# Sharing the regroup DMAs of the expert loop between the SP and Activation queues

A Trainium2 kernel in raw Bass, reviewed for correctness before it was run.

## The reference

~~~python
import numpy as np
import jax
import jax.numpy as jnp
def _softmax(x, axis=-1):
    return jax.nn.softmax(x, axis=axis)
def _gelu(x):
    return jax.nn.gelu(x, approximate=True)
def _silu(x):
    return jax.nn.silu(x)
def _sigmoid(x):
    return jax.nn.sigmoid(x)
def _layernorm(x, axis=-1, eps=1e-05):
    m = jnp.mean(x, axis=axis, keepdims=True)
    v = jnp.var(x, axis=axis, keepdims=True)
    return (x - m) / jnp.sqrt(v + eps)
def _scatter_add(tgt, idx, src, axis=0):
    return tgt.at[idx].add(src)
def _segment_sum(src, seg, n):
    return jax.ops.segment_sum(src, seg, n)
kernel_name = 'mk_decoder_postln_d1_seqx_r4_83625c'
def setup_inputs(seed: int=0):
    np.random.seed(seed)
    _w = jnp.asarray
    def _rec_inputs():
        import jax
        import jax.numpy as jnp
        _rk = jax.random.key(seed)
        x = -0.0002928 + 1 * jax.random.normal(jax.random.fold_in(_rk, 1), (4, 512, 256), jnp.float32)
        _lenS = 512 - jax.random.randint(jax.random.fold_in(_rk, 7), (4,), 0, max(1, 512 // 4) + 1, jnp.int32)
        _lenS2 = 512 - jax.random.randint(jax.random.fold_in(_rk, 8), (4,), 0, max(1, 512 // 4) + 1, jnp.int32)
        _ctx_1024P = jax.random.normal(jax.random.fold_in(_rk, 11), (4, 16, 256), jnp.float32)
        _ctx_1024c = jax.random.dirichlet(jax.random.fold_in(_rk, 511), 0.3 * jnp.ones((16,), jnp.float32), (4, 512))
        _ctx_1024t = jnp.einsum('bsk,bkd->bsd', _ctx_1024c, _ctx_1024P)
        _ctx_1024t = _ctx_1024t * jax.lax.rsqrt(jnp.mean(jnp.square(_ctx_1024t)) + 1e-12) * 0.953939
        ctx_1024 = -1.39393e-06 + 0.999914 * (_ctx_1024t + 0.3 * jax.random.normal(jax.random.fold_in(_rk, 611), (4, 512, 256), jnp.float32))
        return (x, ctx_1024)
    x, ctx_1024 = _rec_inputs()
    def _L0_attn_setup():
        import jax, jax.numpy as jnp
        import numpy as np
        D_MODEL = 256
        D_STATE = 16
        D_CONV = 4
        EXPAND = 2
        D_INNER = EXPAND * D_MODEL
        DT_MIN, DT_MAX = (0.001, 0.1)
        BATCH, SEQ = (4, 512)
        def _silu(v):
            return v * jax.nn.sigmoid(v)
        key = jax.random.key(seed)
        ks = jax.random.split(key, 5)
        x = jax.random.normal(ks[0], (BATCH, SEQ, D_MODEL), jnp.float32)
        W_in = jax.random.normal(ks[1], (2 * D_INNER, D_MODEL), jnp.float32) / np.sqrt(D_MODEL)
        conv_w = jax.random.normal(ks[2], (D_INNER, D_CONV), jnp.float32) / np.sqrt(D_CONV)
        conv_b = jnp.zeros((D_INNER,), jnp.float32)
        W_xproj = jax.random.normal(ks[3], (2 * D_STATE + 1, D_INNER), jnp.float32) / np.sqrt(D_INNER)
        A_log = jnp.log(jnp.arange(1, D_STATE + 1, dtype=jnp.float32))
        D_param = jnp.ones((D_INNER,), jnp.float32)
        W_out = jax.random.normal(ks[4], (D_MODEL, D_INNER), jnp.float32) / np.sqrt(D_INNER)
        return dict(x=x, W_in=W_in, conv_w=conv_w, conv_b=conv_b, W_xproj=W_xproj, A_log=A_log, D_param=D_param, W_out=W_out)
    _L0_attn_all = _L0_attn_setup()
    _L0_attn_in = {k: v for k, v in _L0_attn_all.items() if k in ('W_in', 'conv_w', 'conv_b', 'W_xproj', 'A_log', 'D_param', 'W_out')}
    del _L0_attn_all
    def _L0_xattn_setup():
        import jax, jax.numpy as jnp
        import numpy as np
        EPS_BACKEND = 1e-06
        NORM_EPS = 1e-06
        NUM_HEADS = 4
        def _mlstm_forward(q, k, v, ig_kernel, ig_bias, fg_kernel, fg_bias, outnorm_weight):
            B, S, E = q.shape
            NH = ig_bias.shape[0]
            DH = E // NH
            gate_input = jnp.concatenate([q, k, v], axis=-1)
            igate = gate_input @ ig_kernel + ig_bias
            fgate = gate_input @ fg_kernel + fg_bias
            qh = q.reshape(B, S, NH, DH).transpose(0, 2, 1, 3)
            kh = k.reshape(B, S, NH, DH).transpose(0, 2, 1, 3)
            vh = v.reshape(B, S, NH, DH).transpose(0, 2, 1, 3)
            ig = igate.transpose(0, 2, 1)
            fg = fgate.transpose(0, 2, 1)
            log_fg = jax.nn.log_sigmoid(fg)
            cums = jnp.concatenate([jnp.zeros((B, NH, 1), log_fg.dtype), jnp.cumsum(log_fg, axis=-1)], axis=-1)
            fg_mat = cums[..., :, None] - cums[..., None, :]
            mask = jnp.tril(jnp.ones((S + 1, S + 1), bool))
            fg_mat = jnp.where(mask, fg_mat, -jnp.inf)[..., 1:, 1:]
            log_D = fg_mat + ig[..., None, :]
            max_log_D = jnp.max(log_D, axis=-1, keepdims=True)
            D = jnp.exp(log_D - max_log_D)
            qk = jnp.einsum('bnsd,bntd->bnst', qh, kh) / jnp.sqrt(jnp.float32(DH))
            C = qk * D
            normalizer = jnp.maximum(jnp.abs(C.sum(-1, keepdims=True)), jnp.exp(-max_log_D))
            h = jnp.einsum('bnst,bntd->bnsd', C / (normalizer + EPS_BACKEND), vh)
            h = h.transpose(0, 2, 1, 3)
            mean = h.mean(-1, keepdims=True)
            var = h.var(-1, keepdims=True)
            hn = (h - mean) * jax.lax.rsqrt(var + NORM_EPS) * outnorm_weight
            return hn.reshape(B, S, E)
        key = jax.random.key(seed)
        ks = jax.random.split(key, 8)
        B, S, E, NH = (2, 512, 256, NUM_HEADS)
        DH = E // NH
        q = jax.random.normal(ks[0], (B, S, E), jnp.float32)
        k = jax.random.normal(ks[1], (B, S, E), jnp.float32)
        v = jax.random.normal(ks[2], (B, S, E), jnp.float32)
        ig_kernel = jax.random.normal(ks[3], (3 * E, NH), jnp.float32) * 0.02
        fg_kernel = jax.random.normal(ks[4], (3 * E, NH), jnp.float32) * 0.02
        ig_bias = jax.random.normal(ks[5], (NH,), jnp.float32) * 0.1
        fg_bias = jnp.linspace(3.0, 6.0, NH, dtype=jnp.float32)
        outnorm_weight = jnp.ones((NH, DH), jnp.float32)
        return {'q': q, 'k': k, 'v': v, 'ig_kernel': ig_kernel, 'ig_bias': ig_bias, 'fg_kernel': fg_kernel, 'fg_bias': fg_bias, 'outnorm_weight': outnorm_weight}
    _L0_xattn_all = _L0_xattn_setup()
    _L0_xattn_in = {k: v for k, v in _L0_xattn_all.items() if k in ('ig_kernel', 'ig_bias', 'fg_kernel', 'fg_bias', 'outnorm_weight')}
    del _L0_xattn_all
    def _L0_ffn_setup():
        import jax, jax.numpy as jnp
        import numpy as np
        E = 8
        JITTER = 0.01
        def _sparse_mixer_routing(logits):
            top_vals, top_idx = jax.lax.top_k(logits, 2)
            eidx = jnp.arange(logits.shape[-1])
            def _multiplier(thr, base_logits, idx):
                factor = jnp.maximum(jnp.abs(logits), thr)
                mask = (thr - logits) / factor > 2.0 * JITTER
                probs = jax.nn.softmax(jnp.where(mask, -jnp.inf, base_logits), axis=-1)
                return jnp.take_along_axis(probs, idx, axis=-1)
            mult1 = _multiplier(top_vals[:, :1], logits, top_idx[:, :1])
            scat = jnp.where(eidx[None, :] == top_idx[:, :1], -jnp.inf, logits)
            mult2 = _multiplier(top_vals[:, 1:2], scat, top_idx[:, 1:2])
            return (jnp.concatenate([mult1, mult2], axis=-1), top_idx)
        key = jax.random.key(seed)
        ks = jax.random.split(key, 5)
        H, F = (256, 1024)
        scale = 0.02
        return {'hidden_states': jax.random.normal(ks[0], (1, 512, H), jnp.float32), 'gate_w': jax.random.normal(ks[1], (H, E), jnp.float32) * scale, 'w1': jax.random.normal(ks[2], (E, H, F), jnp.float32) * scale, 'w2': jax.random.normal(ks[3], (E, F, H), jnp.float32) * scale, 'w3': jax.random.normal(ks[4], (E, H, F), jnp.float32) * scale}
    _L0_ffn_all = _L0_ffn_setup()
    _L0_ffn_in = {k: v for k, v in _L0_ffn_all.items() if k in ('gate_w', 'w1', 'w2', 'w3')}
    del _L0_ffn_all
    return {'x': x, 'ctx_1024': ctx_1024, 'L0_attn_W_in': _L0_attn_in['W_in'], 'L0_attn_conv_w': _L0_attn_in['conv_w'], 'L0_attn_conv_b': _L0_attn_in['conv_b'], 'L0_attn_W_xproj': _L0_attn_in['W_xproj'], 'L0_attn_A_log': _L0_attn_in['A_log'], 'L0_attn_D_param': _L0_attn_in['D_param'], 'L0_attn_W_out': _L0_attn_in['W_out'], 'L0_xattn_ig_kernel': _L0_xattn_in['ig_kernel'], 'L0_xattn_ig_bias': _L0_xattn_in['ig_bias'], 'L0_xattn_fg_kernel': _L0_xattn_in['fg_kernel'], 'L0_xattn_fg_bias': _L0_xattn_in['fg_bias'], 'L0_xattn_outnorm_weight': _L0_xattn_in['outnorm_weight'], 'L0_ffn_gate_w': _L0_ffn_in['gate_w'], 'L0_ffn_w1': _L0_ffn_in['w1'], 'L0_ffn_w2': _L0_ffn_in['w2'], 'L0_ffn_w3': _L0_ffn_in['w3']}
def reference(x, ctx_1024, L0_attn_W_in, L0_attn_conv_w, L0_attn_conv_b, L0_attn_W_xproj, L0_attn_A_log, L0_attn_D_param, L0_attn_W_out, L0_xattn_ig_kernel, L0_xattn_ig_bias, L0_xattn_fg_kernel, L0_xattn_fg_bias, L0_xattn_outnorm_weight, L0_ffn_gate_w, L0_ffn_w1, L0_ffn_w2, L0_ffn_w3):
    import jax
    import jax.numpy as jnp
    def _L0_attn_ref(x, W_in, conv_w, conv_b, W_xproj, A_log, D_param, W_out):
        import jax, jax.numpy as jnp
        import numpy as np
        D_MODEL = 256
        D_STATE = 16
        D_CONV = 4
        EXPAND = 2
        D_INNER = EXPAND * D_MODEL
        DT_MIN, DT_MAX = (0.001, 0.1)
        BATCH, SEQ = (4, 512)
        def _silu(v):
            return v * jax.nn.sigmoid(v)
        b, l, d = x.shape
        xz = x @ W_in.T
        x_proj, z = jnp.split(xz, 2, axis=-1)
        xp = jnp.pad(x_proj, ((0, 0), (D_CONV - 1, 0), (0, 0)))
        x_conv = conv_b + sum((xp[:, k:k + l, :] * conv_w[:, k] for k in range(D_CONV)))
        x_conv = _silu(x_conv)
        x_dbl = x_conv @ W_xproj.T
        Bmat = x_dbl[..., :D_STATE]
        Cmat = x_dbl[..., D_STATE:2 * D_STATE]
        dt = jnp.clip(jax.nn.softplus(x_dbl[..., -1]), DT_MIN, DT_MAX)
        A = -jnp.exp(A_log)
        def step(h, inp):
            x_t, dt_t, B_t, C_t = inp
            dt_A = jnp.clip(dt_t[:, None] * A, -20.0, 0.0)
            A_bar = jnp.exp(dt_A)[:, None, :]
            B_bar = jnp.clip(dt_t[:, None] * B_t, -10.0, 10.0)[:, None, :]
            h = jnp.clip(A_bar * h + B_bar * x_t[:, :, None], -100.0, 100.0)
            y_t = jnp.einsum('bds,bs->bd', h, C_t)
            return (h, y_t)
        h0 = jnp.zeros((b, D_INNER, D_STATE), x.dtype)
        xs = (jnp.swapaxes(x_conv, 0, 1), jnp.swapaxes(dt, 0, 1), jnp.swapaxes(Bmat, 0, 1), jnp.swapaxes(Cmat, 0, 1))
        _, ys = jax.lax.scan(step, h0, xs)
        y = jnp.swapaxes(ys, 0, 1)
        y = y * _silu(z) + x_conv * D_param
        return y @ W_out.T
    def _L0_xattn_ref(q, k, v, ig_kernel, ig_bias, fg_kernel, fg_bias, outnorm_weight):
        import jax, jax.numpy as jnp
        import numpy as np
        EPS_BACKEND = 1e-06
        NORM_EPS = 1e-06
        NUM_HEADS = 4
        def _mlstm_forward(q, k, v, ig_kernel, ig_bias, fg_kernel, fg_bias, outnorm_weight):
            B, S, E = q.shape
            NH = ig_bias.shape[0]
            DH = E // NH
            gate_input = jnp.concatenate([q, k, v], axis=-1)
            igate = gate_input @ ig_kernel + ig_bias
            fgate = gate_input @ fg_kernel + fg_bias
            qh = q.reshape(B, S, NH, DH).transpose(0, 2, 1, 3)
            kh = k.reshape(B, S, NH, DH).transpose(0, 2, 1, 3)
            vh = v.reshape(B, S, NH, DH).transpose(0, 2, 1, 3)
            ig = igate.transpose(0, 2, 1)
            fg = fgate.transpose(0, 2, 1)
            log_fg = jax.nn.log_sigmoid(fg)
            cums = jnp.concatenate([jnp.zeros((B, NH, 1), log_fg.dtype), jnp.cumsum(log_fg, axis=-1)], axis=-1)
            fg_mat = cums[..., :, None] - cums[..., None, :]
            mask = jnp.tril(jnp.ones((S + 1, S + 1), bool))
            fg_mat = jnp.where(mask, fg_mat, -jnp.inf)[..., 1:, 1:]
            log_D = fg_mat + ig[..., None, :]
            max_log_D = jnp.max(log_D, axis=-1, keepdims=True)
            D = jnp.exp(log_D - max_log_D)
            qk = jnp.einsum('bnsd,bntd->bnst', qh, kh) / jnp.sqrt(jnp.float32(DH))
            C = qk * D
            normalizer = jnp.maximum(jnp.abs(C.sum(-1, keepdims=True)), jnp.exp(-max_log_D))
            h = jnp.einsum('bnst,bntd->bnsd', C / (normalizer + EPS_BACKEND), vh)
            h = h.transpose(0, 2, 1, 3)
            mean = h.mean(-1, keepdims=True)
            var = h.var(-1, keepdims=True)
            hn = (h - mean) * jax.lax.rsqrt(var + NORM_EPS) * outnorm_weight
            return hn.reshape(B, S, E)
        return _mlstm_forward(q, k, v, ig_kernel, ig_bias, fg_kernel, fg_bias, outnorm_weight)
    def _L0_ffn_ref(hidden_states, gate_w, w1, w2, w3):
        import jax, jax.numpy as jnp
        import numpy as np
        E = 8
        JITTER = 0.01
        def _sparse_mixer_routing(logits):
            top_vals, top_idx = jax.lax.top_k(logits, 2)
            eidx = jnp.arange(logits.shape[-1])
            def _multiplier(thr, base_logits, idx):
                factor = jnp.maximum(jnp.abs(logits), thr)
                mask = (thr - logits) / factor > 2.0 * JITTER
                probs = jax.nn.softmax(jnp.where(mask, -jnp.inf, base_logits), axis=-1)
                return jnp.take_along_axis(probs, idx, axis=-1)
            mult1 = _multiplier(top_vals[:, :1], logits, top_idx[:, :1])
            scat = jnp.where(eidx[None, :] == top_idx[:, :1], -jnp.inf, logits)
            mult2 = _multiplier(top_vals[:, 1:2], scat, top_idx[:, 1:2])
            return (jnp.concatenate([mult1, mult2], axis=-1), top_idx)
        B, S, H = hidden_states.shape
        x = hidden_states.reshape(-1, H)
        logits = x @ gate_w
        mult, sel = _sparse_mixer_routing(logits)
        w = jnp.sum(mult[:, :, None] * (sel[:, :, None] == jnp.arange(E)[None, None, :]), axis=1)
        h = jax.nn.silu(jnp.einsum('th,ehf->etf', x, w1)) * jnp.einsum('th,ehf->etf', x, w3)
        out = jnp.einsum('etf,efh,te->th', h, w2, w)
        return out.reshape(B, S, H)
    x = _layernorm(x + _L0_attn_ref(x, L0_attn_W_in, L0_attn_conv_w, L0_attn_conv_b, L0_attn_W_xproj, L0_attn_A_log, L0_attn_D_param, L0_attn_W_out), axis=-1)
    x = _layernorm(x + _L0_xattn_ref(x, ctx_1024, ctx_1024, L0_xattn_ig_kernel, L0_xattn_ig_bias, L0_xattn_fg_kernel, L0_xattn_fg_bias, L0_xattn_outnorm_weight), axis=-1)
    x = _layernorm(x + _L0_ffn_ref(x, L0_ffn_gate_w, L0_ffn_w1, L0_ffn_w2, L0_ffn_w3), axis=-1)
    return x
_drawn_inputs = setup_inputs
def setup_inputs(seed=0):
    import zlib
    import numpy as np
    out = dict(_drawn_inputs(seed))
    spreads = {'L0_attn_conv_b': (0.0, 0.1),
     'L0_attn_D_param': (1.0, 0.2),
     'L0_xattn_outnorm_weight': (1.0, 0.2)}
    factors = {}
    for name, (base, spread) in spreads.items():
        noise = np.random.default_rng([zlib.crc32(name.encode()), seed]).standard_normal(out[name].shape)
        drawn = base * np.exp(spread * noise) if base else spread * noise
        out[name] = jnp.asarray(drawn.astype(out[name].dtype))
    for name, factor in factors.items():
        out[name] = (out[name] * factor).astype(out[name].dtype)
    return out
~~~

## The kernel before

This version passed the check below.

Parts that the change does not touch are left out, as marked.

~~~python
from contextlib import ExitStack
import concourse.bass as bass
from concourse import mybir
F32 = mybir.dt.float32
F32R = mybir.dt.float32r
BF16 = mybir.dt.bfloat16
I32 = mybir.dt.int32
ALU = mybir.AluOpType
ACT = mybir.ActivationFunctionType
AX_X = mybir.AxisListType.X
RMAX = bass.bass_isa.ReduceOp.max
P = 128
B, S, D = 4, 512, 256
T = B * S
NQ = S // P
NT = T // P
KD = D // P
DI = 2 * D
NJ = DI // P
NS, NSP = 16, 32
TAPS = 4
NX = 2 * NS + 1
CH = 32
NC = P // CH
H = 4
DH = D // H
DV = DH + 1
E, F = 8, 1024
HALF = F // 2
NB = 48
REGION = T + P
ROW = D + 4
WCOLS = 2 * KD * F + (F // P) * D
SURE = 2 * T // P // 2
DT_MIN, DT_MAX = 0.001, 0.1
CLIP = 100.0
JITTER2 = 0.02
BIG = 3.0e38
HORNER = 10
GATES_LAST = (B - 1) * NJ
UNITS = tuple((NQ * b, NQ) for b in range(B - 1)) + ((NT - NQ, NQ - 1), (NT - 1, 1))
TURN_AT = {NQ * (b + 2): b for b in range(B - 2)}
LOGITS_AT = {i + 1: b for i, b in TURN_AT.items()}
RANK_AT = {i + 2: b for i, b in TURN_AT.items()}
KEEP = 4
ENDS = ((0, 2), (2, 4), (6, 4), (10, 4), (14, 2))
LO_PARTS = 12
LONG = 2
BUSY = (4, 6, 4, 6)
WARM = (8, 3, 3, 6)
CBUFS = 6
KW_POOL = 3
EARLY = 2 * NQ
LEAD = 3 * NQ
STATE_LIMIT, DECAY_LIMIT = 99.0, 80.0
def decoder_kernel(nc, x, xT, ctx, ctxT, w_inT, conv_w, conv_b, w_xT, a_log, d_param, w_outT, gate_k, gate_b,
                   outnorm, router_w, w_exp, out):
    slots = nc.dram_tensor("slots", [(E * REGION) + P, ROW], F32).ap()
    total = nc.dram_tensor("total", [T + P, D], F32).ap()
    yscan = nc.dram_tensor("scan_out", [P, B, NJ, S], F32).ap()
    coef = nc.dram_tensor("scan_coef", [S, 3 * B * NS], F32).ap()
    with ExitStack() as stack:
        def sb(name, cols, dt=F32):
            return stack.enter_context(nc.sbuf_tensor(name, [P, cols], dt))
        def sem(name):
            return stack.enter_context(nc.semaphore(name))
# ... lines 67 to 69 left out
        with ExitStack() as early:
            region1, region2, region3, region4 = (
                early.enter_context(nc.sbuf_tensor(f"region{k + 1}", [P, n], F32))[:, :] for k, n in enumerate((n1, n2, n3, n4)))
        with nc.sbuf_tensor("under_wstage", [P, n1 + n2 + n3], F32), nc.sbuf_tensor("wstage", [P, WCOLS], F32) as raw:
# ... lines 74 to 104 left out
        behind = carve(region2, at, (P,))
        ediff = carve(region2, at, (NC - 1, NT, NS))
        la = carve(region2, at, (NT, 4 * NS))
        ra = carve(region2, at, (NT, 4 * NS))
# ... lines 109 to 172 left out
        rest = sb("rest", P)
        since = sb("since", (NC - 1) * P)
        gkpad = since[:, 0:2 * KD * NSP].rearrange("p (k n) -> p k n", k=2 * KD)
        before16 = sb("before16", P, BF16)
# ... lines 177 to 179 left out
        notfirst, lastpart = sb("notfirst", 1), sb("lastpart", 1)
        mask_la = sb("mask_la", NC - 1)
        mask_ra = sb("mask_ra", NC - 1)
        eid = sb("eid", E)
        eoff = sb("eoff", E)
# ... lines 185 to 238 left out
        at, flat = [0], xcol.rearrange("p k t -> p (k t)")
        hgrp = carve(flat, at, (2, NC, 2 * 4, CH))
        hmid = carve(flat, at, (2, NC, 2 * 4, CH))
        hend = hmid[:, 0].rearrange("p a c r -> p (a c r)").rearrange("p (u n) -> p u n", u=2)
        assert at[0] <= KD * T
        at = [0]
# ... lines 245 to 279 left out
        bank = [stack.enter_context(nc.psum_tensor(f"bank{k}", [P, 512], F32)) for k in range(8)]
# ... lines 281 to 355 left out
        WPARTS = 6
        WPART = WCOLS // WPARTS
        ACT_PART = 2 * WCOLS // 3
        UP_PART = ACT_PART // 2
# ... lines 360 to 388 left out
        w_loaded, w_hi, w_ready, w_again, w_step = (sem(n) for n in ("w_loaded", "w_hi", "w_ready", "w_again", "w_step"))
        w_lo, w_part, w_rest, pool_gate, act_gate, sp_gate = (sem(n) for n in (
            "w_lo", "w_part", "w_rest", "pool_gate", "act_gate", "sp_gate"))
        w_up_loaded, w_down_loaded, w_low_up = (sem(n) for n in ("w_up_loaded", "w_down_loaded", "w_low_up"))
        xg_loaded = [sem(f"xg{s}_loaded") for s in range(2)]
        meta_kept = sem("meta_kept")
        grouped = [sem(f"h{s}_grouped") for s in range(2)]
        (xg_turned, xgh_done, xgT_done, meta_step, meta_done, up_done, sil_done, mid_done, turned, hTh_done, hTl_done, down_done,
         rid_done, yout_done) = (sem(n) for n in (
             "xg_turned", "xgh_done", "xgT_done", "meta_step", "meta_done", "up_done", "silu_done", "mid_done", "h_turned",
             "hTh_done", "hTl_done", "down_done", "rid_done", "yout_done"))
        y_sent = [sem(f"y{s}_sent") for s in range(2)]
        total_set = sem("total_set")
        slots_cleared, first_loaded, first_silu, first_high = (sem(n) for n in (
# ... lines 403 to 426 left out
        def _(sp):
# ... lines 428 to 440 left out
            sp.dma_start(wxT[:, :, 0:NX], w_xT.rearrange("(j p) n -> p j n", p=P)).then_inc(ld_conv, 16)
            for b in range(1, B):
                input_of(b)
            sp.dma_start(xtok[:, :, 0:D], x.rearrange("(i p) d -> p i d", p=P)).then_inc(ld_x, 16)
            sp.dma_start(woutT, w_outT.rearrange("(j p) d -> p j d", p=P)).then_inc(ld_x, 16)
            sp.dma_start(dpar[:, :], d_param).then_inc(ld_small, 16)
            sp.dma_start(alog[:, :], a_log.partition_broadcast(P)).then_inc(ld_small, 16)
            sp.dma_start(gk, gate_k.rearrange("(k p) g -> p k g", p=P)).then_inc(ld_small, 16)
            sp.dma_start(gb[:, :], gate_b.partition_broadcast(P)).then_inc(ld_small, 16)
            sp.dma_start(onw[:, :], outnorm.partition_broadcast(P)).then_inc(ld_small, 16)
            sp.dma_start(rw, router_w.rearrange("(k p) e -> p k e", p=P)).then_inc(ld_small, 16)
            sp.wait_ge(consts_done, 1)
            sp.dma_start(total[T:T + P, :], padrow[:, 0:D]).then_inc(total_set, 16)
            for e in range(E + 1):
                n = REGION // P if e < E else 1
                sp.dma_start(slots[e * REGION:e * REGION + n * P, :].rearrange("(n p) c -> p n c", p=P),
                             bc(padrow[:, :], 1, [P, n, ROW])).then_inc(slots_cleared, 16)
            sp.wait_ge(scan_checked, 1)
            for item in (("laT", 0), ("laT", 1), ("raT", 0), ("raT", 1)):
                wait_filled(sp, item)
            wait_drained(sp, "cumD")
            sp.dma_start(ctxc, ctxT.rearrange("(k p) t -> p k t", p=P)).then_inc(ld_ctx, 16)
            for h in range(H):
                sp.dma_start(vaug[:, :, h, 0:DH], ctx.rearrange("(i p) (h d) -> h p i d", p=P, h=H)[h]).then_inc(ld_ctx, 16)
            for b in range(B):
                for o in range(2):
                    wait_filled(sp, ("o", b, o))
            def residual(u):
                first, n = UNITS[u]
                sp.wait_ge(x2_done, u + 1)
                sp.dma_start(total[first * P:(first + n) * P, :].rearrange("(i p) d -> p i d", p=P),
                             xtok[:, first:first + n, 0:D]).then_inc(total_set, 16)
            sp.dma_start(wstage, w_exp[0]).then_inc(w_loaded, 16)
            for u in range(2):
                residual(u)
            sp.wait_ge(w_ready, 1)
            sp.dma_start(wstage, w_exp[1]).then_inc(w_loaded, 16)
            for u in range(2, len(UNITS)):
                residual(u)
            sp.wait_ge(scattered, 16 * 2 * EARLY)
            sp.dma_start(fxg, slots[0:P, :]).then_inc(first_loaded, 16)
            sp.wait_ge(scattered, 16 * 2 * LEAD)
            sp.dma_start(xg[:, 0], slots[P:2 * P, :]).then_inc(xg_loaded[0], 16)
            sp.wait_ge(tables_done, 1)
            npair = sp.value_load(tab_n[0:1, 0:1], min_val=SURE, max_val=NB // 2)
            slot = sp.value_load(tab_slot[0:1, 1:2], min_val=0, max_val=E * REGION)
            sp.wait_ge(last_scattered, 16 * 2 * (NT - LEAD))
            sp.dma_start(xg[:, 1], slots[bass.ds(slot, P), :]).then_inc(xg_loaded[1], 16)
            sp.wait_ge(events_done, 1)
            events = sp.value_load(tab_n[0:1, 2:3], min_val=2, max_val=E)
            def regroup(g, s):
                if not isinstance(g, int) or g >= 2:
                    sp.wait_ge(turned, 2 * g - 2)
                    sp.sem_inc(sp_gate, 1)
                sp.wait_ge(mid_done, 2 * g + 2)
                for c in range(NC):
                    sp.dma_start(hgrp[CH * c:CH * (c + 1), s].rearrange("p a q r -> p (a q r)"),
                                 hmid[:, s, c].rearrange("p q r -> p (q r)")).then_inc(grouped[s], 16)
            def expert_of(n):
                return sp.value_load(tab_ev[0:1, bass.ds(n, 1)], min_val=0, max_val=E - 1)
            def load_up(e, half):
                part = slice(half * UP_PART, (half + 1) * UP_PART)
                sp.dma_start(wstage[:, part], w_exp[bass.ds(e, 1)].squeeze(0)[:, part]).then_inc(w_up_loaded, 16)
            def load_down(e):
                sp.dma_start(wstage[:, ACT_PART:], w_exp[bass.ds(e, 1)].squeeze(0)[:, ACT_PART:]).then_inc(w_down_loaded, 16)
            def event_of(g):
                return sp.value_load(tab_event[0:1, bass.ds(g, 1)], min_val=1, max_val=E - 1)
            def load_ahead(g):
                begun = sp.value_load(tab_load[0:1, bass.ds(g, 1)], min_val=0, max_val=7)
                far = not isinstance(g, int) or g > 3
                with sp.If(begun > 0):
                    for n in range(2 if far else 1):
                        with sp.If((begun & (1 << n)) > 0):
                            event = event_of(g - (n + 1))
                            e = expert_of(event + 2)
                            sp.wait_ge(w_low_up, 2 * event + n)
                            load_up(e, n)
                    if far:
                        with sp.If((begun & 4) > 0):
                            event = event_of(g - 3)
                            e = expert_of(event + 2)
                            sp.wait_ge(w_ready, event + 2)
                            load_down(e)
            sp.wait_ge(y_sent[1], 16)
            regroup(0, 0)
            regroup(1, 1)
            with sp.If(events > 2):
                sp.wait_ge(w_ready, 2)
                e = expert_of(2)
                for half in range(2):
                    load_up(e, half)
            regroup(2, 0)
            with sp.If(events > 2):
                load_down(expert_of(2))
            load_ahead(2)
            def pair(p):
                regroup(2 * p - 1, 1)
                load_ahead(2 * p - 1)
                regroup(2 * p, 0)
                load_ahead(2 * p)
            all_pairs(sp, pair)
            for s in range(2):
                for landed, count in ((xg_loaded[s], 16 * npair + 16), (y_sent[s], 16 * npair + 16 * s)):
                    sp.wait_ge(landed, count)
                    sp.sem_inc(sp_gate, 1)
            def rows_of(t, u):
                first, n = ENDS[u]
                return t[first * P:(first + n) * P, :].rearrange("(i p) d -> p i d", p=P)
            for u, (first, n) in enumerate(ENDS):
                sp.dma_start(ya[:, first:first + n, :], rows_of(total, u)).then_inc(y_back[u], 16)
            for u, (first, n) in enumerate(ENDS):
# ... lines 552 to 554 left out
        def scan_step_by_step(pool):
# ... lines 556 to 577 left out
            with pool.Fori(0, S // per) as it:
# ... lines 579 to 581 left out
                for s in range(per):
# ... lines 583 to 592 left out
                    step(pool.tensor_tensor(fb_h, fb_h, fb_t, ALU.add))
                    pool.sem_inc(fb_gate, 1)
                    step(pool.tensor_scalar(fb_h, fb_h, CLIP, -CLIP, ALU.min, ALU.max))
                    step(pool.tensor_tensor(fb_t, fb_h, bc(c[:, 2], 2, full), ALU.mult))
# ... lines 597 to 599 left out
                    step(pool.tensor_tensor(fb_y[:, :, :, s:s + 1], fb_t[:, :, :, 0:1], fb_t[:, :, :, 1:2], ALU.add))
                pool.sem_inc(fb_gate, 1)
                pool.dma_start(yscan.rearrange("p b j t -> p (b j) t")[:, :, bass.ds(it * per, per)],
                               fb_y.rearrange("p b j t -> p (b j) t")).then_inc(fb_out, 16)
# ... lines 604 to 607 left out
        def _(pool):
# ... lines 609 to 613 left out
            def keep(ap, pattern, base, cm, op=ALU.is_ge, fill=0.0, out=None):
                link(pool.affine_select(out=out if out is not None else ap, in_=ap, pattern=pattern, compare_op=op,
                                        fill=fill, base=base, channel_multiplier=cm))
            link(pool.memset(ident[:, :], 0.0))
# ... lines 618 to 621 left out
            keep(ones[:, :], [[1, P]], 0, -1, out=tri[:, :])
            keep(tri[:, :].rearrange("p (c t) -> p c t", t=CH), [[-CH, NC], [0, CH]], 0, 1,
                 out=tri32[:, :].rearrange("p (c t) -> p c t", t=CH))
            keep(ones[:, :], [[-1, P]], -1, 1, out=behind)
            keep(behind.rearrange("p (c t) -> p c t", t=CH), [[CH, NC], [0, CH]], CH - 1, -1,
                 out=rest[:, :].rearrange("p (c t) -> p c t", t=CH))
            for r in range(NC - 1):
                keep(tri[:, :], [[0, P]], -CH * (r + 1), 1, out=since[:, r * P:(r + 1) * P])
            keep(ones[:, 0:NC - 1], [[-CH, NC - 1]], 0, 1, out=mask_la[:, :])
            keep(mask_la[:, :], [[CH, NC - 1]], CH - 1, -1)
            keep(ones[:, 0:NC - 1], [[-CH, NC - 1]], -CH, 1, out=mask_ra[:, :])
            link(pool.memset(ones16[:, :], 1.0))
            keep(ones16[:, :], [[1, P]], 0, -1, ALU.is_gt, out=before16[:, :])
# ... lines 635 to 663 left out
            with pool.If(pool.value_load(bad[0:1, 0:1], min_val=0, max_val=1) > 0):
                scan_step_by_step(pool)
            pool.sem_inc(scan_checked, 1)
            asked = [0]
            def rsqrt(n, at=0):
# ... lines 669 to 711 left out
            pool.wait_ge(w_lo, WPARTS)
            pool.sem_inc(w_ready, 1)
            rsqrt(NQ * H)
            head_weights(0)
# ... lines 716 to 736 left out
            pool.indirect_dma_start(out=total, out_offset=bass.IndirectOffsetOnAxis(ap=frid[:, 0:1], axis=0),
                                    in_=fyout, in_offset=None, compute_op=ALU.add).then_inc(y_sent[1], 16)
            pool.wait_ge(w_hi, 2)
            pool.wait_ge(events_done, 1)
# ... lines 741 to 746 left out
            with pool.If(e > 1):
# ... lines 748 to 752 left out
                pool.wait_ge(w_step, 2)
            pool.sem_inc(w_low_up, 1)
            pool.sem_inc(w_ready, 1)
            def event_of(g):
                return pool.value_load(tab_event[0:1, bass.ds(g, 1)], min_val=1, max_val=E - 1)
            def next_off(g):
                return pool.value_load(tab_noff[0:1, bass.ds(g, 1)], min_val=0, max_val=max(slot_at))
            def low_up(g):
                event, off = event_of(g), next_off(g)
                pool.wait_ge(w_hi, event + 2)
                pool.sem_inc(pool_gate, 1)
                for half in range(2):
                    part = slice(half * UP_PART, (half + 1) * UP_PART)
                    pool.tensor_tensor(lo_of(off)[:, part], wstage[:, part], hi_of(off).bitcast(F32)[:, part],
                                       ALU.subtract).then_inc(w_low_up, 1)
            def split_down(g):
# ... lines 769 to 771 left out
                pool.wait_ge(down_done, 2 * g)
                pool.sem_inc(pool_gate, 1)
                pool.tensor_tensor(hi_of(off)[:, ACT_PART:], wstage[:, ACT_PART:], bc(zero[:, 0], 1, [P, WCOLS - ACT_PART]),
                                   ALU.add).then_inc(w_rest, 1)
                pool.wait_ge(w_rest, event)
                pool.sem_inc(pool_gate, 1)
                pool.tensor_tensor(lo_of(off)[:, ACT_PART:], wstage[:, ACT_PART:], hi_of(off).bitcast(F32)[:, ACT_PART:],
                                   ALU.subtract).then_inc(w_ready, 1)
            def send_block(g, s):
                pool.wait_ge(y_sent[1 - s], 8 * (g + s) if s else 8 * g + 16)
                pool.wait_ge(yout_done, g + 1)
                pool.sem_inc(pool_gate, 1)
                pool.indirect_dma_start(out=total, out_offset=bass.IndirectOffsetOnAxis(ap=rid[:, s:s + 1], axis=0),
                                        in_=yout[:, s], in_offset=None, compute_op=ALU.add).then_inc(y_sent[s], 16)
            def begins(g):
                return pool.value_load(tab_first[0:1, bass.ds(g, 1)], min_val=0, max_val=1) > 0
            def pair(p):
                for s in range(2):
                    g = 2 * p + s
                    if isinstance(g, int) and g == 0:
                        continue
                    if not isinstance(g, int) or g >= 2:
                        send_block(g - 2, s)
                        with pool.If(begins(g - 1)):
# ... lines 796 to 807 left out
        def _(act):
# ... lines 809 to 878 left out
            with act.If(clipped < 1):
                for j in range(NJ):
                    for b in range(B):
                        wait_filled(act, ("y", b, j))
                        act.sem_inc(y_ready, 1)
            with act.If(clipped > 0):
                for j in range(NJ):
# ... lines 886 to 958 left out
                first, n = UNITS[u]
                act.wait_ge(scale2_done, u + 1)
                for i in range(first, first + n):
                    row = xtok[:, i, 0:D]
                    ins = act.activation(row, row, ACT.Identity, bias=shift2[:, i:i + 1], scale=scale2[:, i:i + 1])
                ins.then_inc(x2_done, 1)
            weigh_keys(0, range(KW_POOL, NQ * (NQ - 1) // 2))
            decays(0)
            states(0)
            for i in range(NT):
                b, c = divmod(i, NQ)
                if i + 1 < NT:
                    decays(i + 1)
                    if c == NQ - 1:
                        states(b + 1)
                if i in RANK_AT:
                    router_exp(RANK_AT[i])
                if i in TURN_AT:
                    norm2_turned(TURN_AT[i])
                if b + 1 < B and c in (1, 2):
                    weigh_keys(b + 1, range(3 * c - 3, 3 * c))
                if b and c == NQ - 1:
                    norm2_apply(b - 1)
            norm2_turned(B - 2)
            for u in range(B - 1, len(UNITS)):
                norm2_apply(u)
            for u in range(B - 1, len(UNITS)):
                norm2_turned(u)
            router_exp(B - 2)
            router_exp(B - 1)
            for u in range(2):
                wait_filled(act, ("f1", u))
                act.activation(fmid[:, u], ps(("f1", u))[:, :], ACT.Silu).then_inc(first_silu, 1)
            for u in range(2):
                wait_filled(act, ("fhT", u))
                act.copy(fhTh[:, u], ps(("fhT", u))[:, :].rearrange("p (c t) -> p c t", t=P)).then_inc(first_high, 1)
            wait_filled(act, ("num", NT - 1))
            act.wait_ge(w_loaded, 32)
            act.copy(hi_of(slot_at[1]), wstage).then_inc(w_hi, 1)
            def slot_of(g):
                return act.value_load(tab_slot[0:1, bass.ds(g, 1)], min_val=0, max_val=E * REGION)
            def load_rows(g, s):
                slot = slot_of(g)
                act.wait_ge(xg_turned, g - 1)
                act.sem_inc(act_gate, 1)
                act.wait_ge(meta_done, g - 1)
                act.dma_start(xg[:, s], slots[bass.ds(slot, P), :]).then_inc(xg_loaded[s], 16)
            def silu(g, u):
                act.wait_ge(up_done, 2 * g + (u + 1))
                act.activation(gsil[:, u], bank[2 * u][:, :], ACT.Silu).then_inc(sil_done, 1)
            def high_turned(g, u):
                act.wait_ge(turned, 2 * g + (u + 1))
                if not isinstance(g, int) or g:
                    act.wait_ge(down_done, 2 * g + (u - 1))
                act.copy(hTh[:, u], bank[4 + u][:, :].rearrange("p (c t) -> p c t", t=P)).then_inc(hTh_done, 1)
            def high_up(g):
                with act.If(act.value_load(tab_first[0:1, bass.ds(g, 1)], min_val=0, max_val=1) > 0):
                    event = act.value_load(tab_event[0:1, bass.ds(g, 1)], min_val=1, max_val=E - 1)
                    off = act.value_load(tab_noff[0:1, bass.ds(g, 1)], min_val=0, max_val=max(slot_at))
                    act.wait_ge(up_done, 2 * g)
                    act.wait_ge(w_up_loaded, 32 * event)
                    act.sem_inc(act_gate, 1)
                    act.copy(hi_of(off)[:, 0:ACT_PART], wstage[:, 0:ACT_PART]).then_inc(w_hi, 1)
            def pair(p):
                for s in range(2):
                    g = 2 * p + s
                    silu(g, 0)
                    if isinstance(g, int) and g == 0:
                        silu(g, 1)
                        act.wait_ge(tables_done, 1)
                        act.wait_ge(scattered, 16 * 2 * LEAD)
                        act.wait_ge(last_scattered, 16 * 2 * (NT - LEAD))
                        load_rows(g + 2, s)
                        wait_filled(act, "fy")
                        act.wait_ge(events_done, 1)
                        continue
                    load_rows(g + 2, s)
                    silu(g, 1)
                    for u in range(2):
                        high_turned(g - 1, u)
                    high_up(g)
            pair(0)
            pair(1)
            all_pairs(act, pair)
            last = (act.value_load(tab_n[0:1, 1:2], min_val=2 * SURE - 2, max_val=NB - 2) + 1)
            for u in range(2):
                act.wait_ge(turned, 2 * last + (u + 1))
                act.copy(endTh[:, u], bank[2 * u][:, :].rearrange("p (c t) -> p c t", t=P)).then_inc(hTh_done, 1)
            for u, (first, n) in enumerate(ENDS):
                act.wait_ge(shift_done, u + 1)
                for k in range(first, first + n):
                    row = ya[:, k, :]
                    ins = act.activation(row, row, ACT.Identity, bias=shift[:, k:k + 1], scale=rsy[:, k:k + 1])
                ins.then_inc(fin_done, 1)
        @block.vector
        def _(dve):
            count = [0]
            def link(ins):
                count[0] += 1
                ins.then_inc(dve_step, 1)
                dve.wait_ge(dve_step, count[0])
            def note(ins, s, value):
                ins.then_inc(s, 1)
                dve.wait_ge(s, value)
            def convolve(n):
                j = n % NJ
                src, dst = ps(("xp", n)), cbuf[:, n % CBUFS]
                dve.wait_ge(tap_done, n + 1)
                for late in range(1, TAPS):
                    k = TAPS - 1 - late
                    ins = dve.scalar_tensor_tensor(dst[:, late:S], src[:, 0:S - late], convw[:, j, k:k + 1], dst[:, late:S],
                                                   ALU.mult, ALU.add)
                    if k:
                        link(ins)
                note(ins, conv_done, n + 1)
                dve.sem_inc(drained[place[("xp", n)][0]], 1)
            def scan_inputs(b):
                wait_filled(dve, ("xd", b))
                drain(("xd", b), dve.tensor_copy(xdbl.rearrange("p (q b) n -> p b q n", b=B)[:, b],
                                                 ps(("xd", b))[:, 0:NQ * NX].rearrange("p (q n) -> p q n", n=NX)))
            def largest_input(b):
                for q in range(NQ):
                    wait_drained(dve, ("xt", NQ * b + q))
                    ins = dve.tensor_reduce(xmax[:, B * q + b:B * q + b + 1], xct(b, q), AX_X, ALU.max,
                                            apply_absolute_value=True)
                return ins
            dve.wait_ge(ld_taps, 16 * 2)
            for n in range(B * NJ):
                convolve(n)
                if n % NJ == 2 and n > NJ:
                    scan_inputs(n // NJ - 1)
                    if n < (B - 1) * NJ:
                        link(largest_input(n // NJ - 1))
            dve.wait_ge(consts_done, 1)
# ... lines 1093 to 1112 left out
            dve.wait_ge(cumexp_done, 2)
            dve.sem_inc(drained[place["cumB"][0]], 1)
            for r in range(NC - 1):
                ins = dve.scalar_tensor_tensor(ra[:, :, r * NS:(r + 1) * NS], ediff[:, r], mask_ra[:, r:r + 1],
                                               cmat, ALU.mult, ALU.mult)
            note(ins, ra_done, 1)
            dve.wait_ge(cumexp_done, 4)
            dve.sem_inc(drained[place["cumC"][0]], 1)
            for r in range(NC - 1):
                ins = dve.scalar_tensor_tensor(la[:, :, r * NS:(r + 1) * NS], la[:, :, 3 * NS:4 * NS], mask_la[:, r:r + 1],
                                               bbar, ALU.mult, ALU.mult)
# ... lines 1124 to 1126 left out
            link(dve.tensor_reduce(guard[:, 1:2], ps("cumA")[:, 0:256], AX_X, ALU.min, negate=True))
            dve.sem_inc(drained[place["cumA"][0]], 1)
            wait_drained(dve, "abT")
            wait_filled(dve, "vbT")
# ... lines 1131 to 1134 left out
            for q in range(NQ - 1):
# ... lines 1136 to 1142 left out
                wait_drained(dve, ("S", q))
            dve.sem_inc(hst_done, 1)
            dve.wait_ge(guard_red, 1)
            link(dve.tensor_scalar(guardall[:, 0:1], guardall[:, 0:1], STATE_LIMIT, None, ALU.is_lt))
# ... lines 1147 to 1166 left out
            def ask(var, add, at=0):
                asked[0] += 1
                n = var.shape[1]
                if isinstance(add, float):
                    ins = dve.tensor_scalar(rsv[:, at:at + n], var, add, None, ALU.add)
                else:
# ... lines 1173 to 1233 left out
            for q in range(1, NQ):
                link(dve.tensor_tensor(lfpre[:, :, q, :], lfpre[:, :, q - 1, :], lf4[:, :, q - 1, :], ALU.add))
            dve.sem_inc(lf_done, 1)
            wait_filled(dve, "cum")
            csum = ps("cum")[:, 0:NT * H].rearrange("p (i h) -> p i h", h=H)
# ... lines 1239 to 1245 left out
            note(dve.tensor_tensor_scan(mrow, ps("aT")[:, :], zero[:, :].to_broadcast([P, S]), -BIG, ALU.max, ALU.add), mrow_done, 1)
            dve.sem_inc(drained[place["aT"][0]], 1)
            note(dve.tensor_tensor(zsel, bc(ident[:, :], 1, [P, NQ, P]), bc(mrow[:, P - 1:S:P], 2, [P, NQ, P]), ALU.mult),
                 z_done, 1)
# ... lines 1250 to 1279 left out
            def weights(i):
# ... lines 1281 to 1284 left out
                for par, item in ((0, ("sA", i)), (1, ("sB", i))):
# ... lines 1286 to 1295 left out
                    else:
                        dve.wait_ge(prob_done, 2 * i + par + 1)
                        dve.sem_inc(drained[place[item][0]], 1)
            def sums_of(i):
                b, c = divmod(i, NQ)
# ... lines 1301 to 1483 left out
            def row_meta(g, s):
# ... lines 1485 to 1492 left out
                chain(dve.tensor_scalar(first, xg[:, s, D + 1:D + 2], eblk[:, bass.ds(g, 1)], None, ALU.is_equal))
                if isinstance(g, int) and g == 0:
                    trash = padrow[:, D:D + 1]
                    link(dve.tensor_scalar(m[:, 5:6], xg[:, s, D:D + 1], trash, leading[:, 0:1], ALU.subtract, ALU.mult))
# ... lines 1497 to 1567 left out
            def keep_meta(g, s):
                dve.wait_ge(meta_done, g + 1)
                if not isinstance(g, int) or g >= 2:
                    dve.wait_ge(yout_done, g - 1)
                dve.tensor_copy(kept[:, s], meta[:, s, 3:5]).then_inc(meta_kept, 1)
            def middle(g, s, u):
                dve.wait_ge(sil_done, 2 * g + (u + 1))
                by_part = "p (c a r) -> p c a r"
                dve.tensor_tensor(hmid[:, s, :, 4 * u:4 * u + 4].rearrange("p a c r -> p c a r"),
                                  gsil[:, u].rearrange(by_part, a=NC, r=CH),
                                  bank[2 * u + 1][:, :].rearrange(by_part, a=NC, r=CH), ALU.mult).then_inc(mid_done, 1)
            def turn(g, s, u):
                if u == 0:
                    dve.wait_ge(grouped[s], 32 * (g - s) + 64)
                if not isinstance(g, int) or g:
                    dve.wait_ge(hTl_done, 2 * g + (u - 1))
                dve.transpose(bank[4 + u][:, :].rearrange("p (c r a) -> p c a r", a=NC, r=CH),
                              hgrp[:, s, :, 4 * u:4 * u + 4].rearrange("p a c r -> p c a r")).then_inc(turned, 1)
            def low_turned(g, u, turned_in, high, low):
                dve.wait_ge(hTh_done, 2 * g + (u + 1))
                dve.tensor_tensor(low[:, u], turned_in[:, :].rearrange("p (c t) -> p c t", t=P), high[:, u].bitcast(F32),
                                  ALU.subtract).then_inc(hTl_done, 1)
            def weigh(g, s):
                dve.wait_ge(meta_kept, g + 1)
                if not isinstance(g, int) or g >= 2:
                    dve.wait_ge(y_sent[s], 8 * (g - s) + 16 * s)
                dve.tensor_copy(rid[:, s:s + 1], kept[:, s, 0:1]).then_inc(rid_done, 1)
                dve.wait_ge(rid_done, g + 1)
                dve.wait_ge(down_done, 2 * g + 2)
                dve.tensor_scalar(yout[:, s], bank[6][:, 0:D], kept[:, s, 1:2], None, ALU.mult).then_inc(yout_done, 1)
            def pair(p):
                for s in range(2):
                    g = 2 * p + s
                    if isinstance(g, int) and g == 0:
                        middle(g, s, 0)
                        rows(g + 1, 1 - s)
# ... lines 1604 to 1613 left out
                    for u in range(2):
                        low_turned(g - 1, u, bank[4 + u], hTh, hTl)
                    if not isinstance(g, int) or g >= 2:
                        weigh(g - 2, s)
            pair(0)
# ... lines 1619 to 1621 left out
            for u in range(2):
                dve.tensor_tensor(hend[:, u], gsil[:, u], bank[2 * u + 1][:, :], ALU.mult).then_inc(mid_done, 1)
            keep_meta(last, 1)
            for u in range(2):
# ... lines 1626 to 1639 left out
        def _(pe):
# ... lines 1641 to 1959 left out
            def ranks(g):
                here = NQ * g
                tiles = NQ + (g == B - 1 or here + NQ in (EARLY, LEAD))
                o = claim(("rk", g))[:, 0:tiles * E].rearrange("p (q e) -> p q e", e=E)
                for j in range(here):
# ... lines 1965 to 1982 left out
            THREE = ((0, 0), (0, 1), (1, 0))
# ... lines 1984 to 2003 left out
            def turn_rows(g, s):
                pe.wait_ge(xg_loaded[s], 8 * (g - s) + 16)
                if isinstance(g, int) and g == 0:
                    wait_drained(pe, ("f3", 1))
                else:
# ... lines 2009 to 2044 left out
            def up(g, s, u, off):
                pe.wait_ge(xgT_done, g + 1)
                if not isinstance(g, int) or g:
                    pe.wait_ge(mid_done, 2 * g + (u - 1))
                for m in range(2):
                    for k in range(KD):
# ... lines 2051 to 2055 left out
            def down(g, u, off, high, low):
                pe.wait_ge(hTh_done, 2 * g + (u + 1))
                pe.wait_ge(hTl_done, 2 * g + (u + 1))
                if u == 0 and (not isinstance(g, int) or g):
                    pe.wait_ge(yout_done, g)
                for c in range(4):
# ... lines 2062 to 2066 left out
            def last_turn(g, u):
                pe.wait_ge(mid_done, 2 * g + (u + 3))
                for c in range(4):
                    mm = pe.transpose(bank[2 * u][:, c * P:(c + 1) * P], hend[:, u, c * P:(c + 1) * P], ident[:, :])
                mm.then_inc(turned, 1)
            def event_of(g):
                return pe.value_load(tab_event[0:1, bass.ds(g, 1)]) & (E - 1)
            def offset_of(event):
                return ((event & 1) * (slot_at[1] - slot_at[0]) + slot_at[0]).with_bounds(min_val=0, max_val=max(slot_at))
            def pair(p):
                for s in range(2):
                    g = 2 * p + s
                    if isinstance(g, int) and g == 0:
                        up(g, s, 0, slot_at[0])
                        wait_drained(pe, "fy")
# ... lines 2082 to 2090 left out
                    up(g, s, 1, off)
                    if isinstance(g, int) and g == 1:
                        continue
                    off = offset_of(event_of(g - 2))
# ... lines 2095 to 2108 left out
_INS = ["x", "xT", "ctx", "ctxT", "w_inT", "conv_w", "conv_b", "w_xT", "a_log", "d_param", "w_outT", "gate_k", "gate_b",
        "outnorm", "router_w", "w_exp"]
def kernel(**inputs):
# ... lines 2112 to 2130 left out
    for name in _INS:
        v = np.ascontiguousarray(laid[name])
        arrays[f"in_{name}"] = v
        args.append(nc.dram_tensor(f"in_{name}", v.shape, mybir.dt.from_np(v.dtype), kind="ExternalInput").ap())
    args.append(nc.dram_tensor("out", (T, D), F32, kind="ExternalOutput").ap())
# ... lines 2136 to 2139 left out
~~~

## The change

Each block's gated middle activations are moved from `hmid` to `hgrp` by four SBUF-to-SBUF DMAs, one per group of 32 destination partitions, and all four were issued from SP. The change leaves the first two on SP and gives the last two to the Activation engine through a matching `regroup` in its pair loop. Issue time is shared between two sequencers, and SP is freer for its weight loads. The `grouped[s]` counts stay at 64 per block, so the Vector engine's waits are kept as they are.

~~~diff
--- before.py
+++ after.py
@@ -492,9 +492,9 @@
                 if not isinstance(g, int) or g >= 2:
                     sp.wait_ge(turned, 2 * g - 2)
                     sp.sem_inc(sp_gate, 1)
                 sp.wait_ge(mid_done, 2 * g + 2)
-                for c in range(NC):
+                for c in range(NC // 2):
                     sp.dma_start(hgrp[CH * c:CH * (c + 1), s].rearrange("p a q r -> p (a q r)"),
                                  hmid[:, s, c].rearrange("p q r -> p (q r)")).then_inc(grouped[s], 16)
             def expert_of(n):
                 return sp.value_load(tab_ev[0:1, bass.ds(n, 1)], min_val=0, max_val=E - 1)
@@ -1010,8 +1010,16 @@
                 act.wait_ge(turned, 2 * g + (u + 1))
                 if not isinstance(g, int) or g:
                     act.wait_ge(down_done, 2 * g + (u - 1))
                 act.copy(hTh[:, u], bank[4 + u][:, :].rearrange("p (c t) -> p c t", t=P)).then_inc(hTh_done, 1)
+            def regroup(g, s):
+                if not isinstance(g, int) or g >= 2:
+                    act.wait_ge(turned, 2 * g - 2)
+                    act.sem_inc(act_gate, 1)
+                act.wait_ge(mid_done, 2 * g + 2)
+                for c in range(NC // 2, NC):
+                    act.dma_start(hgrp[CH * c:CH * (c + 1), s].rearrange("p a q r -> p (a q r)"),
+                                  hmid[:, s, c].rearrange("p q r -> p (q r)")).then_inc(grouped[s], 16)
             def high_up(g):
                 with act.If(act.value_load(tab_first[0:1, bass.ds(g, 1)], min_val=0, max_val=1) > 0):
                     event = act.value_load(tab_event[0:1, bass.ds(g, 1)], min_val=1, max_val=E - 1)
                     off = act.value_load(tab_noff[0:1, bass.ds(g, 1)], min_val=0, max_val=max(slot_at))
@@ -1030,11 +1038,14 @@
                         act.wait_ge(last_scattered, 16 * 2 * (NT - LEAD))
                         load_rows(g + 2, s)
                         wait_filled(act, "fy")
                         act.wait_ge(events_done, 1)
+                        act.wait_ge(y_sent[1], 16)
+                        regroup(g, s)
                         continue
                     load_rows(g + 2, s)
                     silu(g, 1)
+                    regroup(g, s)
                     for u in range(2):
                         high_turned(g - 1, u)
                     high_up(g)
             pair(0)
~~~

## The check

The check is the build for the chip, then a run in the instruction-level simulator with its race detector on. The run must end, and the outputs must be finite and agree with the reference within bounds. The ways it can end:

A. it passes
B. a data race: two accesses to the same memory (SBUF, PSUM or DRAM) that nothing orders, a PSUM bank conflict among them
C. a semaphore race: a wait that different increments can meet, or an increment or clear that is not ordered with a wait and can change what the wait sees
D. deadlock or hang: instructions wait on each other for ever, whether the build finds the cycle, the simulator stops, or the run times out
E. NaN or inf turns up in an output or on the way
F. wrong values: finite, but they differ from the reference by more than the check allows
G. a read of memory that was never written or still holds another tile's data, or an access out of bounds
H. the build refuses the kernel: no space, an operand or instruction that the hardware rules do not allow, or a check of the builder such as low-precision accumulation
I. the chip stops the program with an error

## The review, before the run

**Counts on `grouped[s]`.** SP now adds 2 × 16 and ACT 2 × 16 per block, 64 in all. `turn` waits for `32 * (g - s) + 64`: 64 at g = s, 128 at g = s + 2, and so on. Neither queue can start block g before `turned >= 2 * g - 2`, which means both halves of `turn(g-2)` are done, and that turn already waited for the full count of block g-2. So no increment of a later block can fill an earlier wait. The Trainium skill's DMA page says only the full 16 per DMA proves that the data landed. Each wait asks for all four DMAs in full, so two queues sharing the semaphore is sound.

**`hmid[:, s]`.** `middle` writes it on DVE, and both queues wait `mid_done >= 2 * g + 2` before reading. Block g+2 overwrites it in DVE step g+2. `turn(g)` must precede `low_turned(g)` in step g+1, so its `grouped` wait already covers the ACT reads. Safe.

**`hgrp[:, s]`.** The queues write disjoint partitions, 0–63 and 64–127. Reuse is guarded on ACT by the same `turned` wait as on SP. For the first use, ACT repeats SP's `y_sent[1], 16` wait. It also waits on `mid_done`, which brings DVE's history of the earlier `xcol` contents.

**Deadlock.** ACT now runs `silu(g,1)`, then waits for `middle(g,s,1)`, then runs `high_turned(g-1)`.
- `middle(g,s,1)` needs `silu(g,1)`, already issued, and PE's `up(g,1)`, which needs `mid_done >= 2g`.
- On DVE, both `low_turned(g-1)` calls, the consumers of `high_turned(g-1)`, come at the end of the step, after the middles.
- `turn(g-1)` needs the regroup of g-1 and `low_turned(g-2)`, both from the previous step.
- At g = 0, the `y_sent[1]` wait needs the first block's output. PE waits for `fy` to be drained between its two `up` calls of step 0, so this does not need ACT's step 1.
- SP's `load_ahead` and Pool's `low_up` gain no edge that closes a cycle.

**Trip counts, the least trusted place.** SP's pairs regroup `2p-1` and `2p`, ending at `2*npair-2`. ACT's pairs cover `2p` and `2p+1`, ending at `last = 2*npair-1`. ACT therefore issues two extra DMAs for the last block, with no SP half.
- Their wait is `mid_done >= 2*last+2`. The uniform DVE pair loop still runs `middle(last)`. The `hend` products then add two more counts, which agrees with `last_turn` waiting `2 * g + (u + 3)`. So the wait is met and ACT does not hang.
- The extra DMAs read `hmid[:, 1]` and write `hgrp[64:128, 1]`. `hend` is a view of `hmid[:, 0]`, so it does not overlap. `turn(last-2)` has finished with `hgrp[:, 1]`, and no `turn(last)` runs, because PE turns `hend`.
- The extra 32 on `grouped[1]` meet no later wait.
- Nothing waits for these two DMAs. If `ya` or another end-of-kernel buffer lay over `xcol` columns 1024–2047, its writes would race with them. The definition of `ya` is not shown. The final waits on `xg_loaded` before the `ya` loads hint at sharing with the `xg` area instead, and `hgrp` with `hmid` fill `xcol` exactly (2048 + 2048 = 4096 columns). A rule against DMAs not awaited at the end would also catch them.

**Rewritten `hmid[:, 0]` at the end.** `hend` overwrites it after `turn(last-1)` waited for all four DMAs of block last-1. Safe.

**Build rules.** ACT already issues DMAs inside this loop (`load_rows`). The access patterns are unchanged and static in `s`. The two register-valued waits are separated by `act_gate`, as on SP. Few new register values are needed: `2*g+2` is already used by `silu`.

**Numerics and layout.** The copies are identical and only the issuing engine differs. Every byte of `hgrp` is still written before each `turn`.

Chances: A 79%, B 8%, C 4%, D 5%, E 0.5%, F 1%, G 1%, H 1%, I 0.5%.

Forecast: A

## The result

The version failed with a semaphore race.

~~~text
SemaphoreRace: The program ends on core 0 but no engine of the core is ordered after these semaphore increments. Wait for each on core 0 before the program ends (a plain Pool drain also waits for Pool's own DMAs):
  semaphore $205 h1_grouped: Activation (I-3741) (incremented it to 1104), Activation (I-3742) (incremented it to 1120)
~~~

## The repair

A later version passed the same check. Against the failing version:

~~~diff
--- before.py
+++ after.py
@@ -1024,33 +1024,33 @@
                     event = act.value_load(tab_event[0:1, bass.ds(g, 1)], min_val=1, max_val=E - 1)
                     off = act.value_load(tab_noff[0:1, bass.ds(g, 1)], min_val=0, max_val=max(slot_at))
                     act.wait_ge(up_done, 2 * g)
                     act.wait_ge(w_up_loaded, 32 * event)
                     act.sem_inc(act_gate, 1)
                     act.copy(hi_of(off)[:, 0:ACT_PART], wstage[:, 0:ACT_PART]).then_inc(w_hi, 1)
             def pair(p):
                 for s in range(2):
                     g = 2 * p + s
+                    if not isinstance(g, int) or g:
+                        regroup(g - 1, 1 - s)
                     silu(g, 0)
                     if isinstance(g, int) and g == 0:
                         silu(g, 1)
                         act.wait_ge(tables_done, 1)
                         act.wait_ge(scattered, 16 * 2 * LEAD)
                         act.wait_ge(last_scattered, 16 * 2 * (NT - LEAD))
                         load_rows(g + 2, s)
                         wait_filled(act, "fy")
                         act.wait_ge(events_done, 1)
                         act.wait_ge(y_sent[1], 16)
-                        regroup(g, s)
                         continue
                     load_rows(g + 2, s)
                     silu(g, 1)
-                    regroup(g, s)
                     for u in range(2):
                         high_turned(g - 1, u)
                     high_up(g)
             pair(0)
             pair(1)
             all_pairs(act, pair)
             last = (act.value_load(tab_n[0:1, 1:2], min_val=2 * SURE - 2, max_val=NB - 2) + 1)
             for u in range(2):
                 act.wait_ge(turned, 2 * last + (u + 1))
~~~

## Which parts matter

Each of these was run through the same check:

- only the part of the repair at lines 1033 to 1033 (from `silu(g, 0)`) of the failing version: failed with a data race ("RaceCondition: Single-core race (core 0) / WRITE(xcol) without proper synchronization with prior op WRITE(xcol) that updates h0_grouped to 32, but this WRITE only waited on h0_grouped >= 0. Both are SDMA packets (numbered per (queue, engine) ring, over the whole run, in the order their producers registered them): prior is packets on HWDGE queue of Activation (qActDynamicHW) engines 0,1,2,3,4,5,6,7,8,9,10,11,12,13,14,15 (#1 on engine 0); current is packets on HWDGE queue of Activation (qActDynamicHW) engines 0,1,2,3,4,5,6,7,8,9,10,11,12,13,14,15 (#3 on en")
- only the part of the repair at lines 1043 to 1043 (from `regroup(g, s)`) of the failing version: deadlocked ("DeadlockException: Deadlock detected! / simulate(): machine quiescent with 19 timeline(s) still parked — deadlock: /   core 0 I-1648: parked on SemWait { wait: SyncWait { sync_type: semaphore, id: 219, ant_name: Some("yout_done"), wait_mode: sem_ge_imm, wait_value: Some(1), wait_reg: None }, receive_overhead_ns: 8 }")
- only the part of the repair at lines 1047 to 1047 (from `regroup(g, s)`) of the failing version: deadlocked ("DeadlockException: Deadlock detected! / simulate(): machine quiescent with 5 timeline(s) still parked — deadlock: /   core 0 I-1648: parked on SemWait { wait: SyncWait { sync_type: semaphore, id: 219, ant_name: Some("yout_done"), wait_mode: sem_ge_imm, wait_value: Some(1), wait_reg: None }, receive_overhead_ns: 8 }")
- the repair without its part at lines 1033 to 1033 (from `silu(g, 0)`) of the failing version: deadlocked ("DeadlockException: Deadlock detected! / simulate(): machine quiescent with 19 timeline(s) still parked — deadlock: /   core 0 I-1648: parked on SemWait { wait: SyncWait { sync_type: semaphore, id: 219, ant_name: Some("yout_done"), wait_mode: sem_ge_imm, wait_value: Some(1), wait_reg: None }, receive_overhead_ns: 8 }")
- the repair without its part at lines 1043 to 1043 (from `regroup(g, s)`) of the failing version: failed with a data race ("RaceCondition: Single-core race (core 0) / WRITE(xcol) without proper synchronization with prior op WRITE(xcol) that updates h0_grouped to 32, but this WRITE only waited on h0_grouped >= 0. Both are SDMA packets (numbered per (queue, engine) ring, over the whole run, in the order their producers registered them): prior is packets on HWDGE queue of Activation (qActDynamicHW) engines 0,1,2,3,4,5,6,7,8,9,10,11,12,13,14,15 (#1 on engine 0); current is packets on HWDGE queue of Activation (qActDynamicHW) engines 0,1,2,3,4,5,6,7,8,9,10,11,12,13,14,15 (#3 on en")
- the repair without its part at lines 1047 to 1047 (from `regroup(g, s)`) of the failing version: failed with a data race ("RaceCondition: Single-core race (core 0) / WRITE(xcol) without proper synchronization with prior op WRITE(xcol) that updates h1_grouped to 32, but this WRITE only waited on h1_grouped >= 0. Both are SDMA packets (numbered per (queue, engine) ring, over the whole run, in the order their producers registered them): prior is packets on HWDGE queue of Activation (qActDynamicHW) engines 0,1,2,3,4,5,6,7,8,9,10,11,12,13,14,15 (#4 on engine 0); current is packets on HWDGE queue of Activation (qActDynamicHW) engines 0,1,2,3,4,5,6,7,8,9,10,11,12,13,14,15 (#6 on en")

## Why

**The fault.** The change gives ACT half of each block's regroup but places the call in ACT's own pair loop, whose trips differ from SP's. SP's `pair(p)` calls `regroup(2 * p - 1, 1)` and `regroup(2 * p, 0)`, so SP stops at block `2*npair - 2`. ACT's `pair(p)` runs `g = 2 * p + s` for both `s` and calls `regroup(g, s)`, so ACT goes on to block `2*npair - 1`. That is `last`.

Block `last` does not use this path. DVE multiplies its result into `hend`, and PE's `last_turn` transposes `hend`. ACT still issues two DMAs for it, each adding 16 to `grouped[1]`, and no `turn` ever waits for them.

**The arithmetic.** Each complete odd block adds 64 to `grouped[1]`. The reported values are 1104 and 1120, and 1088 = 17 × 64. So 17 odd blocks (1 to 33) were complete, which makes `npair` 18 and `last` 35. The last wait on the semaphore is the one for block 33: `32 * (g - s) + 64` = 32 × 32 + 64 = 1088. The two ACT DMAs of block 35 then raise it to 1104 and 1120. Those are the two increments the message names. No engine is ordered after them when the program ends.

**The repair.** ACT now calls `regroup(g - 1, 1 - s)` at the head of trip `g`, for `g >= 1`, and the two old calls are removed. ACT therefore covers blocks 0 to `last - 1`, the same set as SP. The two surplus DMAs no longer exist, so the final value of `grouped[1]` equals the last wait. This cures the fault rather than silencing the check, because unused work is removed and not merely waited for.

**The parts.** All three edits belong to one move, and the runs show that none stands alone.

- Adding the new call while keeping the old call at `g == 0` regroups block 0 twice. The second pair writes the same part of `xcol` (where `hgrp` lies) with nothing ordering it after the first, which gives the race on `h0_grouped`, packets #1 and #3. They fit `load_rows(2)` as #0, the first regroup of block 0 as #1 and #2, and its repeat as #3 and #4, if the ACT queue carried nothing earlier.
- Dropping the `g == 0` call but keeping the later old call repeats block 1. The race then falls on `h1_grouped`, packets #4 and #6. The same count gives `load_rows(3)` as #3, block 1 as #4 and #5, and its repeat as #6 and #7.
- Removing an old call without adding the new one leaves a block's `grouped` at 32. In DVE's stream, `turn` for that block comes first, waiting for 64. The `weigh(0)` that raises `yout_done` to 1 comes later, at the end of trip 2. DVE, stopped at `turn`, is the holder. The instruction parked on `yout_done >= 1` waits for it, and ACT never issues the DMAs that would release DVE. The `turn` call itself is in left-out lines, so its exact place is inferred.

**Not settled.** No run shows whether a closing wait would also have passed, for instance `grouped[1]` reaching `32 * (last - 1) + 32` (1120 here) before the end. Nor does any run separate skipping block `last` from issuing the regroup later in ACT's stream. The engine of I-1648 is not shown.

## On a chip

In this run the outputs would probably not suffer: the surplus DMAs write `hgrp[64:128, 1]`, which no later `turn` reads, though whether an end-of-kernel buffer overlays it is not shown. The Trainium skill's page on DMA bandwidth and descriptors says a DMA semaphore must be 0 at its first use, so an increment landing after the program ends could upset a later run if nothing resets it. Whether the runtime would prevent that is not shown.

## The review in hindsight

The review found the cause and chose another letter. Under "Trip counts, the least trusted place" it derived that ACT "issues two extra DMAs for the last block, with no SP half". It went on to "The extra 32 on `grouped[1]` meet no later wait" and "Nothing waits for these two DMAs", and even "A rule against DMAs not awaited at the end would also catch them". It then gave C 4%.

The step that went wrong was treating an increment without a waiter as harmless once the buffers seemed not to overlap. It weighed chiefly damage to data, and although it named a rule against DMAs not awaited at the end, it forecast as if the end of the program needed no ordering after pending DMAs, without checking that.

The code offered a strong sign otherwise. `load_rows(g + 2, s)` also runs past the last block, and SP's tail waits for those unused loads with `(xg_loaded[s], 16 * npair + 16)`, and for the final `y_sent` counts beside them. The review read that wait only as a hint about where `ya` lies. Before the change, the final value of `grouped` also equalled its last wait; afterwards the final value of `grouped[1]` exceeded its last wait by 32, as the review had computed.

The opening claim of "64 in all" per block is false for `last`, which the review later corrects. Its ordering arguments for the other blocks were not contradicted by any run.

## What to carry to other kernels

When part of a loop's DMA work moves to another engine, compare the exact trip sets of the two loops, the first and last trips included, and not only the increments per trip. For every DMA semaphore, compare the final value with the largest wait on it: the checker treats a surplus increment that no engine of the core is ordered after when the program ends as a semaphore race (a plain Pool drain also waits for Pool's own DMAs), even if its data is never read. Moving a call between trips means adding the new place and removing the old one for every trip; here each partial form either wrote a block twice or never completed its count.
